# Rescheduling of the attention phase: block row sums, affine, query turn and their waits across the engines

A Trainium2 kernel in raw Bass, reviewed for correctness before it was run.

## The reference

~~~python
import numpy as np
import jax
import jax.numpy as jnp
def _softmax(x, axis=-1):
    return jax.nn.softmax(x, axis=axis)
def _gelu(x):
    return jax.nn.gelu(x, approximate=True)
def _silu(x):
    return jax.nn.silu(x)
def _sigmoid(x):
    return jax.nn.sigmoid(x)
def _layernorm(x, axis=-1, eps=1e-05):
    m = jnp.mean(x, axis=axis, keepdims=True)
    v = jnp.var(x, axis=axis, keepdims=True)
    return (x - m) / jnp.sqrt(v + eps)
def _scatter_add(tgt, idx, src, axis=0):
    return tgt.at[idx].add(src)
def _segment_sum(src, seg, n):
    return jax.ops.segment_sum(src, seg, n)
kernel_name = 'mk_cond_resid_d2_seqx_r4_64bf8c'
def setup_inputs(seed: int=0):
    np.random.seed(seed)
    _w = jnp.asarray
    def _rec_inputs():
        import jax
        import jax.numpy as jnp
        _rk = jax.random.key(seed)
        x = -0.0003929 + 0.9999 * jax.random.normal(jax.random.fold_in(_rk, 1), (16, 256, 512), jnp.float32)
        _lenS = 256 - jax.random.randint(jax.random.fold_in(_rk, 7), (16,), 0, max(1, 256 // 4) + 1, jnp.int32)
        _lenS2 = 256 - jax.random.randint(jax.random.fold_in(_rk, 8), (16,), 0, max(1, 256 // 4) + 1, jnp.int32)
        cond_2048 = 0.00782532 + 1.00527 * jax.random.normal(jax.random.fold_in(_rk, 11), (16, 512), jnp.float32)
        return (x, cond_2048)
    x, cond_2048 = _rec_inputs()
    def _L0_cond_setup():
        import jax, jax.numpy as jnp
        import numpy as np
        HEADS = 16
        EPS = 1e-06
        def _rms_norm(x, g):
            xf = x.astype(jnp.float32)
            y = xf * jax.lax.rsqrt(jnp.mean(xf * xf, axis=-1, keepdims=True) + EPS)
            return y.astype(x.dtype) * g
        key = jax.random.key(seed)
        ks = jax.random.split(key, 6)
        b, n, dim, emb_dim = (4, 512, 512, 512)
        d_head = dim // HEADS
        return {'x': jax.random.normal(ks[0], (b, n, dim), jnp.float32), 'emb': jax.random.normal(ks[1], (b, 1, emb_dim), jnp.float32), 'W_emb': jax.random.normal(ks[2], (emb_dim, 2 * dim), jnp.float32) * emb_dim ** (-0.5), 'b_emb': jnp.zeros((2 * dim,), jnp.float32), 'g_norm': jnp.ones((dim,), jnp.float32), 'W_qkv': jax.random.normal(ks[3], (dim, 3 * dim), jnp.float32) * dim ** (-0.5), 'g_q': jnp.ones((d_head,), jnp.float32), 'g_k': jnp.ones((d_head,), jnp.float32), 'W_out': jax.random.normal(ks[4], (dim, dim), jnp.float32) * dim ** (-0.5)}
    _L0_cond_all = _L0_cond_setup()
    _L0_cond_in = {k: v for k, v in _L0_cond_all.items() if k in ('W_emb', 'b_emb', 'g_norm', 'W_qkv', 'g_q', 'g_k', 'W_out')}
    del _L0_cond_all
    def _L1_cond_setup():
        import jax, jax.numpy as jnp
        import numpy as np
        B, T, D = (16, 128, 512)
        key = jax.random.key(seed)
        k0, k1, k2, k3 = jax.random.split(key, 4)
        scale = 1.0 / np.sqrt(D)
        return {'initial_state': jax.random.normal(k0, (B, D), jnp.float32), 'inputs': jax.random.normal(k1, (B, T, D), jnp.float32), 'W_ih': jax.random.normal(k2, (D, 3 * D), jnp.float32) * scale, 'W_hh': jax.random.normal(k3, (D, 3 * D), jnp.float32) * scale, 'b_ih': jnp.zeros((3 * D,), jnp.float32), 'b_hh': jnp.zeros((3 * D,), jnp.float32)}
    _L1_cond_all = _L1_cond_setup()
    _L1_cond_in = {k: v for k, v in _L1_cond_all.items() if k in ('W_ih', 'W_hh', 'b_ih', 'b_hh')}
    del _L1_cond_all
    return {'x': x, 'cond_2048': cond_2048, 'L0_cond_W_emb': _L0_cond_in['W_emb'], 'L0_cond_b_emb': _L0_cond_in['b_emb'], 'L0_cond_g_norm': _L0_cond_in['g_norm'], 'L0_cond_W_qkv': _L0_cond_in['W_qkv'], 'L0_cond_g_q': _L0_cond_in['g_q'], 'L0_cond_g_k': _L0_cond_in['g_k'], 'L0_cond_W_out': _L0_cond_in['W_out'], 'L1_cond_W_ih': _L1_cond_in['W_ih'], 'L1_cond_W_hh': _L1_cond_in['W_hh'], 'L1_cond_b_ih': _L1_cond_in['b_ih'], 'L1_cond_b_hh': _L1_cond_in['b_hh']}
def reference(x, cond_2048, L0_cond_W_emb, L0_cond_b_emb, L0_cond_g_norm, L0_cond_W_qkv, L0_cond_g_q, L0_cond_g_k, L0_cond_W_out, L1_cond_W_ih, L1_cond_W_hh, L1_cond_b_ih, L1_cond_b_hh):
    import jax
    import jax.numpy as jnp
    def _L0_cond_ref(x, emb, W_emb, b_emb, g_norm, W_qkv, g_q, g_k, W_out):
        import jax, jax.numpy as jnp
        import numpy as np
        HEADS = 16
        EPS = 1e-06
        def _rms_norm(x, g):
            xf = x.astype(jnp.float32)
            y = xf * jax.lax.rsqrt(jnp.mean(xf * xf, axis=-1, keepdims=True) + EPS)
            return y.astype(x.dtype) * g
        b, n, dim = x.shape
        h = HEADS
        d = dim // h
        scale_shift = emb @ W_emb + b_emb
        scale, shift = jnp.split(scale_shift, 2, axis=-1)
        xn = _rms_norm(x, g_norm) * (1.0 + scale) + shift
        qkv = xn @ W_qkv
        qkv = qkv.reshape(b, n, 3, h, d)
        q, k, v = jnp.moveaxis(qkv, 2, 0)
        q = jnp.swapaxes(q, 1, 2)
        k = jnp.swapaxes(k, 1, 2)
        v = jnp.swapaxes(v, 1, 2)
        q = _rms_norm(q, g_q)
        k = _rms_norm(k, g_k)
        logits = jnp.einsum('bhqd,bhkd->bhqk', q, k) * d ** (-0.5)
        attn = jax.nn.softmax(logits, axis=-1)
        o = jnp.einsum('bhqk,bhkd->bhqd', attn, v)
        o = jnp.swapaxes(o, 1, 2).reshape(b, n, dim)
        return o + o @ W_out
    def _L1_cond_ref(initial_state, inputs, W_ih, W_hh, b_ih, b_hh):
        import jax, jax.numpy as jnp
        import numpy as np
        B, T, D = (16, 128, 512)
        def cell(h, x):
            gi = x @ W_ih + b_ih
            gh = h @ W_hh + b_hh
            i_r, i_z, i_n = jnp.split(gi, 3, axis=-1)
            h_r, h_z, h_n = jnp.split(gh, 3, axis=-1)
            r = jax.nn.sigmoid(i_r + h_r)
            z = jax.nn.sigmoid(i_z + h_z)
            n = jnp.tanh(i_n + r * h_n)
            h_new = (1.0 - z) * n + z * h
            return (h_new, h_new)
        xs = jnp.swapaxes(inputs, 0, 1)
        _, hs = jax.lax.scan(cell, initial_state, xs)
        return jnp.swapaxes(hs, 0, 1)
    x = x + _L0_cond_ref(x, cond_2048[:, None, :], L0_cond_W_emb, L0_cond_b_emb, L0_cond_g_norm, L0_cond_W_qkv, L0_cond_g_q, L0_cond_g_k, L0_cond_W_out)
    x = x + _L1_cond_ref(cond_2048, x, L1_cond_W_ih, L1_cond_W_hh, L1_cond_b_ih, L1_cond_b_hh)
    return x
_drawn_inputs = setup_inputs
def setup_inputs(seed=0):
    import zlib
    import numpy as np
    out = dict(_drawn_inputs(seed))
    spreads = {'L0_cond_b_emb': (0.0, 0.1),
     'L0_cond_g_norm': (1.0, 0.2),
     'L0_cond_g_q': (1.0, 0.6),
     'L0_cond_g_k': (1.0, 0.6),
     'L1_cond_b_ih': (0.0, 0.311),
     'L1_cond_b_hh': (0.0, 0.499)}
    factors = {}
    for name, (base, spread) in spreads.items():
        noise = np.random.default_rng([zlib.crc32(name.encode()), seed]).standard_normal(out[name].shape)
        drawn = base * np.exp(spread * noise) if base else spread * noise
        out[name] = jnp.asarray(drawn.astype(out[name].dtype))
    for name, factor in factors.items():
        out[name] = (out[name] * factor).astype(out[name].dtype)
    return out
~~~

## The kernel before

This version passed the check below.

Parts that the change does not touch are left out, as marked.

~~~python
from contextlib import ExitStack
import concourse.bass as bass
from concourse import mybir
F32 = mybir.dt.float32
F32R = mybir.dt.float32r
BF16 = mybir.dt.bfloat16
ALU = mybir.AluOpType
ACT = mybir.ActivationFunctionType
AXX = mybir.AxisListType.X
NB = 16
T = 256
D = 512
NH = 16
DH = 32
KC = 4
ST = 8
NT = T // ST
NU = NB * 8
NP = NU // 2
EPS = 1e-6
ADDR = 16512
SPACE = 212832
def slots(G):
    b, w = G // 4, G % 4
    n, m = b + 1, b + 2
    if w == 3:
        return [("project", m, 0, 1), ("project", m, 1, 1)] if m < NB else [None, None]
    if w == 0 and n < NB:
        return [("project", n, 1, 0), ("project", n, 0, 0)]
    if w == 1 and n < NB:
        return [("project", n, 0, 2), ("project", n, 1, 2)]
    if b and w == (2 if n < NB else 0):
        return [("out", b - 1, 0), ("out", b - 1, 1)]
    return [None, None]
def within(G):
    b, w = G // 4, G % 4
    return ("turn", b + 1, 0, 0) if w == 1 and b + 1 < NB else None
def behind(G):
    b, w = G // 4, G % 4
    return ("sums", b + 2) if w == 0 and b + 2 < NB else None
PASS = {5: [], 6: [("project", 0, 1, 0)], 7: [("rows", 1, 0)]}
for _G in range(-1, NP):
    for _k, _x in enumerate(slots(_G)):
        if _x:
            PASS[6 + _k].append(_x)
    PASS[5] += [_x for _x in (("maxima", _G + 1) if _G + 1 < NP else None, behind(_G), within(_G)) if _x]
for _i in range(2):
    PASS[6 + _i].append(("out", NB - 1, _i))
BANK = {_x: _k for _k in PASS for _x in PASS[_k]}
EMPTIED = {_x: _n + 1 for _k in PASS for _n, _x in enumerate(PASS[_k])}
NPR = T // 2
XG = [(q, c) for q in range(2) for c in range(KC)]
def nth(b, i, g):
    return 4 * b + 2 * (1 - g) + (i if g or b == 0 else 1 - i)
def cond_resid_kernel(nc, x, cond, W_emb, b_emb, g_norm, W_qkv, g_q, g_k, W_out, W_ih, W_hh, b_ih, b_hh, out):
    xscr = nc.dram_tensor("xscr", [T, NB, D], F32, kind="Internal").ap()
    kscr = nc.dram_tensor("kscr", [T, D], F32, kind="Internal").ap()
    qscr = nc.dram_tensor("qscr", [T // 2, D], F32, kind="Internal").ap()
    xblk = nc.dram_tensor("xblk", [T, NB, D], F32, kind="Internal").ap()
    with ExitStack() as ctx:
        arena = ctx.enter_context(nc.sbuf_tensor("arena", [128, SPACE // 4], F32))
# ... lines 62 to 90 left out
        SEL = sb("SEL", [128, 128], F32R)
# ... lines 92 to 97 left out
        PT = sb("PT", [128, 2, 2, 4, T])
# ... lines 99 to 130 left out
        V = sb("V", [128, 2, 2, D])
# ... lines 132 to 134 left out
        PS = sb("PS", [128, 4, T])
# ... lines 136 to 146 left out
        E = sb("E", [128, NB])
# ... lines 148 to 173 left out
        ps = ctx.enter_context(nc.psum_tensor("ps", [128, 8, 512], F32))
# ... lines 175 to 181 left out
        def sem(name):
            return ctx.enter_context(nc.semaphore(name))
# ... lines 184 to 226 left out
        def _(sp):
            xb_v = xblk.rearrange("(t s) b d -> t (s b) d", s=ST)
            x_j = xscr.rearrange("(t r s) b (j f) -> t j (s b) r f", r=ST // 2, s=2, j=4)
            def load_x(b):
# ... lines 231 to 235 left out
                else:
                    sp.wait_ge(s_xt, b - 2)
                for a in range(4):
                    for c in range(KC):
# ... lines 240 to 343 left out
            load_x1()
            sp.wait_ge(s_S1, NP)
            emptied(sp, ("out", NB - 2, 1))
            load_wih(1)
# ... lines 348 to 359 left out
            o_v = out.rearrange("b (t r s) (j f) -> t j s b r f", r=ST // 2, s=2, j=4)
            def rows(tt, j, k):
                return outG[32 * j + 16 * k:32 * j + 16 * k + 16, tt % 2].rearrange("p (r s) f -> p s r f", s=2)[:, k]
            def store_h(tt, j):
                sp.wait_ge(s_og, ST * (tt + 1))
                for k in range(2):
                    sp.dma_start(o_v[tt, j, k], rows(tt, j, k)).then_inc(s_out[tt % 2], 16)
            def store_most(j):
                for k in range(2):
                    n = ST // 2 - k
                    sp.dma_start(o_v[NT - 1, j, k, :, 0:n, :], rows(NT - 1, j, k)[:, 0:n, :]).then_inc(s_out[(NT - 1) % 2], 16)
            for t in range(T):
                tt, s = t // ST, t % ST
# ... lines 373 to 395 left out
        def _(pe):
            def bank_free(piece):
                if EMPTIED[piece] > 1:
                    pe.wait_ge(s_ev[BANK[piece]], EMPTIED[piece] - 1)
                else:
                    pe.wait_ge(s_aff, 2)
            def x_transpose(b, half, bank):
                v = ps[:, bank, :].rearrange("p (c t) -> p c t", c=2)
                pe.wait_ge(s_xs, 2 * b + 2)
                for k in range(2):
                    for i in range(2):
                        c = 2 * half + k
                        rows = V[:, 0] if b == 1 else xb
                        last = pe.transpose(v[:, k, 128 * i:128 * i + 128], rows[:, i, 128 * c:128 * c + 128], ident)
                last.then_inc(s_xT, 1)
            def project(b, i, g, bank, between=None):
                pB = ps[:, bank, :]
                e2 = b % 2
                m = slice(128 * i, 128 * i + 128)
                n = slice(g * D, (g + 1) * D)
                if b == 1:
                    pe.wait_ge(s_xl0, 3)
                else:
                    pe.wait_ge(s_xlo, 2 * b - 1)
                terms = [(c, xp, wp) for c in range(KC) for xp, wp in ((xh, wqh), (xl, wqh), (xh, wql))]
                for k, (c, xp, wp) in enumerate(terms):
                    if k == 8 and between:
                        between()
                    last = pe.matmul(pB, xp[e2][:, c, m], wp[:, c, n], start=(k == 0), stop=(k == 3 * KC - 1))
                last.then_inc(s_qkv, 1)
            def first_product(i, g, bank, *parts):
                for part in parts:
                    for c in range(KC):
                        first_term(i, g, bank, part, c)
            def first_term(i, g, bank, part, c):
                m = slice(128 * i, 128 * i + 128)
                n = slice(g * D, (g + 1) * D)
                order = (1, 0, 2)[g]
                if part == 0:
                    pe.wait_ge(s_xh0, c + 1)
                    if c % 2 == 0:
                        pe.wait_ge(s_ws, 2 * order + c // 2 + 1)
                elif part == 1 and c % 2 == 0:
                    pe.wait_ge((s_xlo, s_xl0)[c // 2], 1)
                elif part == 2:
                    pe.wait_ge(s_wsd, KC * order + c + 1)
# ... lines 442 to 445 left out
            def warm(n, bank=2):
                for _ in range(n):
                    pe.transpose(ps[:, bank, 0:128], ident, ident)
            def turn(b, i, g, bank):
                r = i
                v = ps[:, bank, :].rearrange("p (c t) -> p c t", c=KC)
# ... lines 452 to 455 left out
            def first_scores(G):
# ... lines 457 to 465 left out
                last.then_inc(s_S1, 1)
            def turn_maxima(G):
                bank_free(("maxima", G))
                pe.wait_ge(s_mx, 2 * G + 2)
# ... lines 470 to 500 left out
                        pe.matmul(pO[32 * j:32 * j + 32, :], V[:, b % 2, k, 32 * h:32 * h + 32], PT[:, G % 2, k, j, :],
                                  start=(k == 0), stop=(k == 1))
            def row_sums(G):
                pe.wait_ge(s_ps, 2 * G + 2)
                for j in range(4):
                    last = pe.matmul(pR[32 * j:32 * j + 32, :], ones, PS[:, j, :], start=True, stop=True)
                last.then_inc(s_pv, 1)
            def out_proj(b, i, between=None):
                bank = BANK["out", b, i]
                m = slice(128 * i, 128 * i + 128)
                pe.wait_ge(s_ol, 4 * b + 4)
                if (b, i) == (0, 0):
                    pe.wait_ge(s_wl, KC)
                for c in range(KC):
                    for k, (op, wp) in enumerate(((oh[(b + 1) % 2], wo_h), (ol[(b + 1) % 2], wo_h), (oh[(b + 1) % 2], wo_l))):
                        if (c, k) == (2, 2) and between:
                            between()
                        last = pe.matmul(ps[:, bank, :], op[:, c, m], wp[:, c, :], start=(c == 0 and k == 0),
                                         stop=(c == KC - 1 and k == 2))
                last.then_inc(s_op, 1)
            def turn_first_x1(bank):
                v = bank.rearrange("p (c t) -> p c t", c=KC)
                pe.wait_ge(s_xf, 16 * (ST + 1))
                for c in range(KC):
                    last = pe.transpose(v[:, c, :], x1n[0][:, 128 * c:128 * c + 128], ident)
                last.then_inc(s_1T, 1)
            def x_group(pr, q, c):
                tt, r = pr // 4, pr % 4
                if (q, c) == (0, 0):
                    pe.wait_ge(s_sd, pr + 1)
                    if pr == 0:
                        pe.wait_ge(s_1k, 1)
# ... lines 533 to 590 left out
            turn(0, 1, 0, 1)
            def sums(m, bank):
                if m == 2:
                    pe.wait_ge(s_gs, 4)
                pe.wait_ge(s_ssp, m - 1)
                pe.matmul(ps[:, bank, 0:8], Gs, ssp, start=True, stop=True).then_inc(s_sums, 1)
            def passed(piece, between=None):
                kind, *a = piece
                bank_free(piece)
                if kind == "project":
                    project(*a, BANK[piece], between)
                elif kind == "turn":
                    turn(*a, BANK[piece])
                elif kind == "sums":
                    sums(*a, BANK[piece])
                else:
                    out_proj(*a, between)
            def fill(piece, between):
                if piece:
                    passed(piece, between)
                elif between:
                    between()
            def group(G):
                first, second = slots(G)
                if G + 1 < NP:
                    first_scores(G + 1)
                if G >= 0:
                    times_v(G)
                    row_sums(G)
                fill(first, (lambda: turn_maxima(G + 1)) if G + 1 < NP else None)
                if G + 1 < NP:
                    scores(G + 1)
                if behind(G):
                    passed(behind(G))
                inner = within(G)
                fill(second, inner and (lambda: passed(inner)))
            for G in range(-1, NP):
                group(G)
            for i in range(2):
                passed(("out", NB - 1, i))
            turn_first_x1(ps[:, 5, :])
            for q, c in XG:
                x_group(0, q, c)
            for t in range(T):
                h, e = window(t), t // 2 % 2
                for q, c in ((0, 0), (0, 1), (1, 0), (0, 2), (0, 3), (1, 1), (1, 2), (1, 3)):
                    if (q, c) == (0, 0):
                        pe.wait_ge(s_hc, 2 * t if t else 1)
                        if t == 0:
                            pe.wait_ge(s_lwh, 192)
                    elif (q, c) == (0, 2) and t:
                        pe.wait_ge(s_hc, 2 * t + 1)
                    for j in range(4):
# ... lines 644 to 652 left out
        def _(v):
            def x_scale(b):
                v.wait_ge(s_rx, 2 * b + 2)
                rows = V[:, 0] if b == 1 else xb
                for i in range(2):
                    v.tensor_scalar(rows[:, i, :], rows[:, i, :], rx[:, i:i + 1], None, ALU.mult).then_inc(s_xs, 1)
            def first_affine(half, bank):
                r = ps[:, bank, :].rearrange("p (c t) -> p c t", c=2)
                v.wait_ge(s_xT, half + 1)
                for k in range(2):
                    c = 2 * half + k
                    if c == 0:
                        v.wait_ge(s_aff, 3)
                    v.tensor_scalar((xf, xf1)[half][:, k, :], r[:, k, :], Aff[:, c, 0:1], Shf[:, c, 0:1], ALU.mult,
                                    ALU.add).then_inc(s_xn, 1)
            def x_sums(m):
                v.wait_ge(s_xsq, m - 1)
                v.tensor_reduce(ssp, sqx, AXX, ALU.add).then_inc(s_ssp, 1)
            def x_mean(m):
                v.wait_ge(s_sums, m - 1)
                if m > 2:
                    v.wait_ge(s_rx, m + 2)
                v.tensor_scalar(msp, ps[:, BANK["sums", m], 0:8], 1.0 / D, EPS, ALU.mult, ALU.add).then_inc(s_ev[BANK["sums", m]], 1)
            def turn_x(m):
                v.wait_ge(s_xs2, m - 1)
                v.transpose(xt, xq).then_inc(s_xt, 1)
            def affine(b, half):
                r = xt.rearrange("p (r c t) -> p c r t", r=8, c=KC)
                v.wait_ge(s_xt, b - 1)
                if b > 2:
                    v.wait_ge(s_xlo, 2 * b + half - 4)
                for k in range(2):
                    c = 2 * half + k
                    done = v.tensor_scalar((xf, xf1)[half][:, k, :].rearrange("p (r t) -> p r t", r=8), r[:, c], Aff[:, c, b:b + 1],
                                           Shf[:, c, b:b + 1], ALU.mult, ALU.add)
                done.then_inc(s_xa, 1)
            def squares(b, i, g):
                k = nth(b, i, g)
                v.wait_ge(s_sq, k + 1)
                if k >= 2:
                    v.wait_ge(s_rq, 2 * (k - 1))
                v.tensor_reduce(ssq[:, k % 2, :], sq[:, k % 2, :].rearrange("p (h d) -> p h d", d=DH), AXX, ALU.add).then_inc(s_red, 1)
            def normalize(b, i, g):
                k = nth(b, i, g)
                rv = (kx if b and g else raw)[:, i, :].rearrange("p (h d) -> p h d", d=DH)
                src = rv if k > 1 else ps[:, 2 + k, :].rearrange("p (h d) -> p h d", d=DH)
                v.wait_ge(s_rq, 2 * k + 2)
                if k == 2:
                    v.wait_ge(s_raw0, 1)
                v.tensor_tensor(rv, src, rq[:, k % 2, :].unsqueeze(2).to_broadcast([128, NH, DH]), ALU.mult).then_inc(s_nrm, 1)
            def keep_turned_k(i):
                v.wait_ge(s_qT, i + 1)
                v.tensor_copy(kT[0][:, :, 128 * i:128 * i + 128],
                              ps[:, i, :].rearrange("p (c t) -> p c t", c=KC)).then_inc(s_qk0[1], 1)
            def turn_k(n):
                v.wait_ge(s_kl, 64 * n)
                v.transpose(kT[n % 2].rearrange("p c (u t) -> p u c t", u=8), kx.rearrange("p i (u c d) -> p (i u) c d", u=4, c=KC)).then_inc(s_kt, 1)
            def turn_q(n):
                v.wait_ge(s_ql, 64 * n)
                v.wait_ge(s_kt, n)
                v.transpose(kx[:, 1, :], raw[:, 1, :]).then_inc(s_qt, 1)
            def x_low(b, half):
                h = slice(2 * half, 2 * half + 2)
                if b:
                    v.wait_ge(s_xh, half + 1)
                else:
                    v.wait_ge(s_xh0, 4)
                v.tensor_tensor(xl[b][:, h, :], (xf, xf1)[half], xh[b][:, h, :].bitcast(F32), ALU.subtract).then_inc(s_xl0, 1)
            def wq_low(g, c):
                n = slice(g * D, (g + 1) * D)
                v.wait_ge(s_ws, 2 * (1, 0, 2)[g] + c // 2 + 1)
                v.tensor_tensor(wql[:, c, n], wstage[:, c, n], wqh[:, c, n].bitcast(F32), ALU.subtract).then_inc(s_wsd, 1)
            def keep_first_v(i):
                v.wait_ge(s_xT, 4)
                v.wait_ge(s_qkv, 5 + i)
                v.tensor_copy(V[:, 0, i, :], ps[:, 5 - i, :]).then_inc(s_v, 1)
            def maxima(G, h):
                j = slice(2 * h, 2 * h + 2)
                v.wait_ge(s_S1, G + 1)
# ... lines 732 to 735 left out
            def add_tiles(G, h):
                j = slice(2 * h, 2 * h + 2)
                v.wait_ge(s_ex, 2 * G + h + 1)
                if G:
                    v.wait_ge(s_pv, G)
                v.tensor_tensor(PS[:, j, :], PT[:, G % 2, 0, j, :], PT[:, G % 2, 1, j, :], ALU.add).then_inc(s_ps, 1)
            def recips(G):
                v.wait_ge(s_pv, G + 1)
# ... lines 744 to 749 left out
                v.transpose(oS[:, G % 2, :].rearrange("p (u k) -> p u k", k=32), rinv.unsqueeze(2).to_broadcast([128, 8, 32])).then_inc(s_rb, 1)
            def scale(G):
                v.wait_ge(s_rb, G + 1)
                v.tensor_tensor(oS[:, G % 2, :], pO, oS[:, G % 2, :], ALU.mult).then_inc(s_o, 1)
            def wo_low(c):
                v.wait_ge(s_woh, c // 2 + 1)
                v.tensor_tensor(wo_l[:, c, :], wout[:, c, :], wo_h[:, c, :].bitcast(F32), ALU.subtract).then_inc(s_wl, 1)
            def out_sum(b, i):
                v.wait_ge(s_op, 2 * b + i + 1)
                v.wait_ge(s_xr[i], 16 * (b + 1))
                if b:
                    v.wait_ge(s_xo[i], 16 * b)
                    v.wait_ge(s_xb[i], 64 * b)
                v.tensor_tensor(x1s[i], ps[:, BANK["out", b, i], :], xres[i], ALU.add).then_inc(s_ev[BANK["out", b, i]], 1)
            def turn_blocks(tt):
                v.wait_ge(s_xl[tt % 2], 64 * ((tt + 1) // 2))
# ... lines 766 to 771 left out
            v.tensor_tensor(E2, ident[:, 0:64].rearrange("p (a b) -> p a b", b=32)[:, :, 0:NB],
                            ident[:, 64:128].rearrange("p (a b) -> p a b", b=32)[:, :, 0:NB], ALU.add).then_inc(s_cTs, 1)
            v.wait_ge(s_cTs, 2)
            v.tensor_tensor(E, E2[:, 0, :], E2[:, 1, :], ALU.add).then_inc(s_cTs, 1)
            x_scale(0)
            v.wait_ge(s_cp, 1)
# ... lines 778 to 783 left out
            v.wait_ge(s_vT, 1)
            v.tensor_tensor(Aff, pss[:, 0:KC, :], vT[:, 0:KC].unsqueeze(2).to_broadcast([128, KC, NB]), ALU.add).then_inc(s_aff, 1)
            v.tensor_tensor(Shf, pss[:, KC:2 * KC, :], vT[:, KC:2 * KC].unsqueeze(2).to_broadcast([128, KC, NB]),
                            ALU.add).then_inc(s_aff, 1)
            v.wait_ge(s_aff, 1)
            v.scalar_tensor_tensor(out=Aff, in0=Aff, scalar=1.0, in1=vT[:, 8:12].unsqueeze(2).to_broadcast([128, KC, NB]),
                                   op0=ALU.add, op1=ALU.mult).then_inc(s_aff, 1)
            first_affine(0, 0)
            first_affine(1, 1)
# ... lines 793 to 797 left out
            v.wait_ge(s_rq, 1)
            v.tensor_scalar(gqs, vT[:, 12:13], float(DH) ** -0.5, None, ALU.mult).then_inc(s_aff, 1)
            v.wait_ge(s_aff, 4)
            v.tensor_tensor(gqs, gqs, vT[:, 13:14], ALU.mult).then_inc(s_aff, 1)
            for c in range(3):
                wq_low(0, c)
# ... lines 804 to 818 left out
            keep_first_v(1)
            maxima(0, 0)
            maxima(0, 1)
            squares(1, 0, 1)
            for G in range(NP):
                b, w = G // 4, G % 4
                n, m = b + 1, b + 2
                add_tiles(G, 0)
                add_tiles(G, 1)
                if G + 1 < NP:
                    maxima(G + 1, 0)
                    maxima(G + 1, 1)
                if w == 0 and n < NB:
                    squares(n, 1, 1)
                    normalize(n, 0, 1)
                elif w == 1 and n < NB:
                    squares(n, 0, 0)
                    normalize(n, 1, 0)
                elif w == 3 and b and n < NB:
                    out_sum(b - 1, 1)
                recips(G)
                scale(G)
                if w == 0 and n < NB:
                    if m < NB:
                        x_sums(m)
                    normalize(n, 1, 1)
                    squares(n, 1, 0)
                    if m < NB:
                        x_mean(m)
                elif w == 1 and n < NB:
                    normalize(n, 0, 0)
                    turn_k(n)
                    if m < NB:
                        turn_x(m)
                        affine(m, 0)
                elif w == 2 and n < NB:
                    if m < NB:
                        affine(m, 1)
                    turn_q(n)
                    if b:
                        out_sum(b - 1, 0)
                elif w == 3 and m < NB:
                    squares(m, 0, 1)
                elif w == 0:
                    out_sum(b - 1, 0)
                elif w == 1:
                    out_sum(b - 1, 1)
                if G in (1, 2):
                    wo_low(2 * G - 2)
                    wo_low(2 * G - 1)
            out_sum(NB - 1, 0)
            v.wait_ge(s_b0, 64)
            v.transpose(turned(1), hG[:, 1, :].rearrange("p (c k) -> p c k", c=KC)).then_inc(s_hc, 1)
            v.wait_ge(s_hc, 1)
            v.wait_ge(s_hz, 3)
            v.transpose(hs, window(0)).then_inc(s_hs, 1)
            out_sum(NB - 1, 1)
            for t in range(T):
                e = t // 2 % 2
                h_old, h_new = hs.rearrange("p c k -> p (c k)"), hG[:, t % 2, :]
                f = [slice(0, 64), slice(64, 128)]
                def r_times_n(q):
                    v.wait_ge(s_tr, 2 * t + q + 1)
                    v.scalar_tensor_tensor(out=v_v[:, q, :], in0=v_rz[:, q, 0:64], scalar=1.0, in1=gb[e][q][:, 0:64],
                                           op0=ALU.add, op1=ALU.mult).then_inc(s_u, 1)
                def before_n(q):
                    v.wait_ge(s_u, 2 * t + q + 1)
                    v.scalar_tensor_tensor(out=v_w[:, q, :], in0=v_v[:, q, :], scalar=0.5, in1=gb[e][q][:, 192:256],
                                           op0=ALU.mult, op1=ALU.add).then_inc(s_w, 1)
                def z_times_h(q):
                    v.wait_ge(s_hs, t + 1)
                    v.scalar_tensor_tensor(out=v_h[:, q, :], in0=v_rz[:, q, 64:128], scalar=1.0, in1=h_old[:, f[q]],
                                           op0=ALU.add, op1=ALU.mult)
                def new_part(q):
                    v.wait_ge(s_n, 2 * t + q + 1)
                    v.tensor_tensor(v_n[:, q, :], v_n[:, q, :], v_c[:, q, :], ALU.mult).then_inc(s_d, 1)
                def new_h(q):
                    v.wait_ge(s_d, 2 * t + q + 1)
                    v.scalar_tensor_tensor(out=h_new[:, f[q]], in0=v_h[:, q, :], scalar=0.5, in1=v_n[:, q, :],
                                           op0=ALU.mult, op1=ALU.add).then_inc(s_h, 1)
                def turn_h(q):
                    if t < T - 1:
# ... lines 901 to 925 left out
            v.tensor_tensor(outG[:, (NT - 1) % 2, ST - 1, :], hG[:, (T - 1) % 2, :], x1g[(NT - 1) % 2][:, ST // 2 - 1, :],
                            ALU.add).then_inc(s_last, 1)
        @block.scalar
        def _(s):
            def square(b, i):
                if b == 1:
                    s.wait_ge(s_x1, 16)
                else:
                    s.wait_ge(s_x, 16 * max(b, 1))
                if b and i == 0:
                    s.wait_ge(s_rx, 2 * b)
                if b or i:
                    s.wait_ge(s_ssx, 2 * b + i)
                s.activation(xsq, (V[:, 0] if b == 1 else xb)[:, i, :], ACT.Square, accum_out=ssx[:, i:i + 1]).then_inc(s_ssx, 1)
            def square_blocks(m):
                s.wait_ge(s_x, 16 + 256 * (m - 1))
                if m == 2:
                    s.wait_ge(s_wsd, 3 * KC)
                else:
                    s.wait_ge(s_ssp, m - 2)
                s.activation(sqx, xq.rearrange("p (r f) -> p r f", r=8), ACT.Square).then_inc(s_xsq, 1)
            def x_high(b, half):
                h = slice(2 * half, 2 * half + 2)
                if b > 1:
                    s.wait_ge(s_xa, 2 * (b - 2) + half + 1)
                    s.wait_ge(s_qkv, 6 * (b - 1))
                elif half:
                    s.wait_ge(s_r11, 1)
                else:
                    emptied(s, ("rows", 1, 0))
                s.copy(xh[b % 2][:, h, :], (xf, xf1)[half]).then_inc(s_xh, 1)
            def first_x_high(c):
                s.wait_ge(s_xn, c + 1)
                s.copy(xh[0][:, c, :], (xf, xf1)[c // 2][:, c % 2, :]).then_inc(s_xh0, 1)
            def second_affine(half, bank):
                r = ps[:, bank, :].rearrange("p (c t) -> p c t", c=2)
                s.wait_ge(s_xT, 3 + half)
                if half == 0:
                    s.wait_ge(s_aff, 5)
                s.wait_ge((s_xlo, s_xl0)[half], 1)
                for k in range(2):
                    c = 2 * half + k
                    done = s.activation((xf, xf1)[half][:, k, :], r[:, k, :], ACT.Identity, bias=Shf[:, c, 1:2], scale=Aff[:, c, 1:2])
                done.then_inc(s_r11 if half else s_ev[bank], 1)
            def keep_raw(b, i, g):
                k = nth(b, i, g)
# ... lines 972 to 995 left out
            def keep_turned_q(b, i):
# ... lines 997 to 1000 left out
                s.activation(qT[b % 2][:, i, :, :], ps[:, bank, :].rearrange("p (c t) -> p c t", c=KC), ACT.Copy,
                             scale=gqs).then_inc(s_ev[bank], 1)
            def scale_q(n):
                s.wait_ge(s_qt, n)
                s.activation(qT[n % 2][:, 1, :, :].rearrange("p c (u t) -> p c u t", u=4),
                             kx[:, 1, :].rearrange("p (u c t) -> p c u t", u=4, c=KC), ACT.Copy, scale=gqs).then_inc(s_q1, 1)
            def keep_v(b, i):
                bank = BANK["project", b, i, 2]
# ... lines 1009 to 1011 left out
                s.copy(V[:, b % 2, i, :], ps[:, bank, :]).then_inc(s_ev[bank], 1)
            def round_k(n):
                if n:
                    s.wait_ge(s_kt, n)
# ... lines 1016 to 1018 left out
                s.copy(kTr, kT[n % 2]).then_inc(s_qr, 1)
            def round_q(n):
                if n:
                    s.wait_ge(s_q1, n)
# ... lines 1023 to 1084 left out
            for i in range(2):
                s.wait_ge(s_qT, 3 + i)
                s.activation(qT[0][:, i, :, :], ps[:, i, :].rearrange("p (c t) -> p c t", c=KC), ACT.Copy,
                             scale=gqs).then_inc(s_qk0[0], 1)
                if i == 0:
                    round_k(0)
# ... lines 1091 to 1094 left out
                    if g == 2:
                        keep_v(b, i)
                    else:
                        keep_raw(b, i, g)
                        square_raw(b, i, g)
            keep_maxima(0)
            keep(slots(-1)[0])
            exps(0, 0)
            exps(0, 1)
            for G in range(NP):
                b, w = G // 4, G % 4
                n, m = b + 1, b + 2
                keep(slots(G - 1)[1])
                if G:
                    high(G - 1)
                if w == 0 and m < NB:
                    square_blocks(m)
                if w == 2 and n < NB:
                    keep_turned_q(n, 0)
                    scale_q(n)
                    round_q(n)
                    if m < NB:
                        x_high(m, 0)
                if G + 1 < NP:
                    keep_maxima(G + 1)
                keep(slots(G)[0])
                if w == 2 and n < NB:
                    round_k(n)
                    if m < NB:
                        x_high(m, 1)
                if G + 1 < NP:
                    exps(G + 1, 0)
                    exps(G + 1, 1)
                if G < 2:
                    if G == 0:
                        s.wait_ge(s_wi, KC)
                    s.copy(wo_h[:, 2 * G:2 * G + 2, :], wout[:, 2 * G:2 * G + 2, :]).then_inc(s_woh, 1)
            high(NP - 1)
            emptied(s, ("out", NB - 1, 0))
            s.dma_start(x1n0[NB - 1:128:NB, :], x1s[0][0:ST, :]).then_inc(s_xf, 16)
            keep_first_x1(ps[:, 5, :])
            def seed(pr):
                e = pr % 2
                s.copy(ps[:, 2 * e:2 * e + 2, 256:512].rearrange("p q (g f) -> p q g f", g=4),
                       Bc.rearrange("p g (q f) -> p q g f", q=2)).then_inc(s_sd, 1)
            s.wait_ge(s_bias, 1)
            s.wait_ge(s_S, NP)
            seed(0)
            seed(1)
            for t in range(T):
                e = t // 2 % 2
                def gates(q):
                    s.wait_ge(s_sum[q], t + 1)
                    s.activation(v_rz[:, q, :], gb[e][q][:, 64:192], ACT.Tanh, scale=0.5).then_inc(s_tr, 1)
                def one_less_z(q):
                    s.wait_ge(s_tr, 2 * t + q + 1)
# ... lines 1151 to 1168 left out
        def _(g_):
            def rsqrt_x(b):
                g_.wait_ge(s_ssx, 2 * b + 2)
                g_.tensor_scalar(msx, ssx, 1.0 / D, EPS, ALU.mult, ALU.add).then_inc(s_rx, 1)
                g_.wait_ge(s_rx, 2 * b + 1)
                if b:
# ... lines 1175 to 1177 left out
                g_.tensor_tensor(rx, msx, mh[:, 0:2], ALU.pow).then_inc(s_rx, 1)
            def scale_blocks(m):
                emptied(g_, ("sums", m))
                g_.tensor_tensor(rxp, msp, mh[:, 0:8], ALU.pow).then_inc(s_rx, 1)
                g_.wait_ge(s_rx, m + 3)
                xv = xq.rearrange("p (r f) -> p r f", r=8)
                g_.tensor_tensor(xv, xv, rxp.unsqueeze(2).to_broadcast([128, 8, 128]), ALU.mult).then_inc(s_xs2, 1)
            def x_low(b, half):
                h = slice(2 * half, 2 * half + 2)
                if b:
                    g_.wait_ge(s_xh, 2 * b + half - 1)
                else:
                    g_.wait_ge(s_xh0, 2)
                g_.tensor_tensor(xl[b % 2][:, h, :], (xf, xf1)[half], xh[b % 2][:, h, :].bitcast(F32), ALU.subtract).then_inc(s_xlo, 1)
            def rsqrt(b, i, g):
                k = nth(b, i, g)
                e = k % 2
                g_.wait_ge(s_red, k + 1)
                g_.tensor_scalar(msq[:, e, :], ssq[:, e, :], 1.0 / DH, EPS, ALU.mult, ALU.add).then_inc(s_rq, 1)
                g_.wait_ge(s_rq, 2 * k + 1)
                if k >= 2:
# ... lines 1199 to 1211 left out
            rsqrt_x(0)
            g_.tensor_tensor(Gt, ident[:, 0:32], ident[:, 32:64], ALU.add).then_inc(s_gs, 1)
            g_.wait_ge(s_gs, 1)
            g_.tensor_tensor(Gt, Gt, ident[:, 64:96], ALU.add).then_inc(s_gs, 1)
            g_.wait_ge(s_gs, 2)
            g_.tensor_tensor(Gt, Gt, ident[:, 96:128], ALU.add).then_inc(s_gs, 1)
            g_.wait_ge(s_gs, 3)
            g_.tensor_copy(Gs.rearrange("p (a k) -> p a k", a=4), Gt.unsqueeze(1).to_broadcast([128, 4, 32])).then_inc(s_gs, 1)
# ... lines 1220 to 1225 left out
            rsqrt(0, 1, 1)
            rsqrt(0, 0, 0)
            rsqrt(0, 1, 0)
            g_.wait_ge(s_v, 1)
            g_.wait_ge(s_lwo, 16)
            for c in range(KC):
                w = wout[:, c, 128 * c:128 * c + 128]
                g_.tensor_tensor(w, w, ident, ALU.add).then_inc(s_wi, 1)
            rsqrt(1, 0, 1)
            for G in range(NP):
                b, w = G // 4, G % 4
                n, m = b + 1, b + 2
                if G:
                    low(G - 1)
                if w == 0 and n < NB:
                    rsqrt(n, 1, 1)
                    rsqrt(n, 1, 0)
                    if m < NB:
                        scale_blocks(m)
                elif w == 1 and n < NB:
                    rsqrt(n, 0, 0)
                elif w == 2 and m < NB:
                    x_low(m, 0)
                    x_low(m, 1)
                elif w == 3 and m < NB:
                    rsqrt(m, 0, 1)
                elif w == 0:
                    g_.wait_ge(s_qkv, 6 * NB)
                    for h in (hG, hTE, hTO):
                        g_.memset(h, 0.0).then_inc(s_hz, 1)
            low(NP - 1)
            g_.wait_ge(s_bl, 192)
            g_.tensor_tensor(Bc[:, 1:3, :], Bc[:, 1:3, :], Bt, ALU.add).then_inc(s_bias, 1)
            for t in range(T - 1):
                tt, k = t // ST, t % ST
                g_.wait_ge(s_h, 2 * t + 2)
                if k == 0:
                    g_.wait_ge(s_xg[tt % 2], 64 * (tt // 2 + 1))
                    if tt >= 2:
                        g_.wait_ge(s_out[tt % 2], 128 * (tt // 2))
                g_.tensor_tensor(outG[:, tt % 2, k, :], hG[:, t % 2, :], x1g[tt % 2][:, k // 2, :],
                                 ALU.add).then_inc(s_og, 1)
_INS = ['x', 'cond_2048', 'L0_cond_W_emb', 'L0_cond_b_emb', 'L0_cond_g_norm', 'L0_cond_W_qkv', 'L0_cond_g_q',
        'L0_cond_g_k', 'L0_cond_W_out', 'L1_cond_W_ih', 'L1_cond_W_hh', 'L1_cond_b_ih', 'L1_cond_b_hh']
_OUTS = [((16, 256, 512), 'float32')]
def kernel(**inputs):
# ... lines 1272 to 1277 left out
    for name in _INS:
        a = _np.ascontiguousarray(inputs[name])
        arrays[f"in_{name}_dram"] = a
        args.append(nc.dram_tensor(f"in_{name}_dram", a.shape, _mybir.dt.from_np(a.dtype), kind="ExternalInput").ap())
    for i, (shape, dtype) in enumerate(_OUTS):
        dt = _mybir.dt.from_np(_np.dtype(dtype))
        args.append(nc.dram_tensor(f"out_{i}_dram", shape, dt, kind="ExternalOutput").ap())
# ... lines 1285 to 1289 left out
~~~

## The change

The change spreads the preparation of later blocks more evenly over the four groups of a block. Row sums for block b+3 are taken in the last group of block b, with block 2 kept in group 0 as a prologue. The affine step moves from the vector engine to the scalar engine, next to `x_high`. The query turn on the tensor engine moves one group later and goes ahead of the maxima in bank 5, so that the vector engine meets its waits with other work already done.

~~~diff
--- before.py
+++ after.py
@@ -33,18 +33,20 @@
         return [("out", b - 1, 0), ("out", b - 1, 1)]
     return [None, None]
 def within(G):
     b, w = G // 4, G % 4
-    return ("turn", b + 1, 0, 0) if w == 1 and b + 1 < NB else None
+    return ("turn", b + 1, 0, 0) if w == 2 and b + 1 < NB else None
+def rows(G):
+    b, w = G // 4, G % 4
+    return 2 if G == 0 else b + 3 if w == 3 and b >= 0 and b + 3 < NB else None
 def behind(G):
-    b, w = G // 4, G % 4
-    return ("sums", b + 2) if w == 0 and b + 2 < NB else None
+    return ("sums", rows(G)) if rows(G) else None
 PASS = {5: [], 6: [("project", 0, 1, 0)], 7: [("rows", 1, 0)]}
 for _G in range(-1, NP):
     for _k, _x in enumerate(slots(_G)):
         if _x:
             PASS[6 + _k].append(_x)
-    PASS[5] += [_x for _x in (("maxima", _G + 1) if _G + 1 < NP else None, behind(_G), within(_G)) if _x]
+    PASS[5] += [_x for _x in (within(_G), ("maxima", _G + 1) if _G + 1 < NP else None, behind(_G)) if _x]
 for _i in range(2):
     PASS[6 + _i].append(("out", NB - 1, _i))
 BANK = {_x: _k for _k in PASS for _x in PASS[_k]}
 EMPTIED = {_x: _n + 1 for _k in PASS for _n, _x in enumerate(PASS[_k])}
@@ -418,10 +420,10 @@
                 else:
                     pe.wait_ge(s_xlo, 2 * b - 1)
                 terms = [(c, xp, wp) for c in range(KC) for xp, wp in ((xh, wqh), (xl, wqh), (xh, wql))]
                 for k, (c, xp, wp) in enumerate(terms):
-                    if k == 8 and between:
-                        between()
+                    if between:
+                        between(k)
                     last = pe.matmul(pB, xp[e2][:, c, m], wp[:, c, n], start=(k == 0), stop=(k == 3 * KC - 1))
                 last.then_inc(s_qkv, 1)
             def first_product(i, g, bank, *parts):
                 for part in parts:
@@ -512,10 +514,10 @@
                 if (b, i) == (0, 0):
                     pe.wait_ge(s_wl, KC)
                 for c in range(KC):
                     for k, (op, wp) in enumerate(((oh[(b + 1) % 2], wo_h), (ol[(b + 1) % 2], wo_h), (oh[(b + 1) % 2], wo_l))):
-                        if (c, k) == (2, 2) and between:
-                            between()
+                        if between:
+                            between(3 * c + k)
                         last = pe.matmul(ps[:, bank, :], op[:, c, m], wp[:, c, :], start=(c == 0 and k == 0),
                                          stop=(c == KC - 1 and k == 2))
                 last.then_inc(s_op, 1)
             def turn_first_x1(bank):
@@ -608,23 +610,28 @@
             def fill(piece, between):
                 if piece:
                     passed(piece, between)
                 elif between:
-                    between()
+                    between(4)
+                    between(8)
             def group(G):
                 first, second = slots(G)
                 if G + 1 < NP:
                     first_scores(G + 1)
                 if G >= 0:
                     times_v(G)
                     row_sums(G)
-                fill(first, (lambda: turn_maxima(G + 1)) if G + 1 < NP else None)
+                def turns(k):
+                    if k == 4 and within(G):
+                        passed(within(G))
+                    if k == 8 and G + 1 < NP:
+                        turn_maxima(G + 1)
+                fill(first, turns)
                 if G + 1 < NP:
                     scores(G + 1)
                 if behind(G):
                     passed(behind(G))
-                inner = within(G)
-                fill(second, inner and (lambda: passed(inner)))
+                fill(second, None)
             for G in range(-1, NP):
                 group(G)
             for i in range(2):
                 passed(("out", NB - 1, i))
@@ -674,19 +681,11 @@
                     v.wait_ge(s_rx, m + 2)
                 v.tensor_scalar(msp, ps[:, BANK["sums", m], 0:8], 1.0 / D, EPS, ALU.mult, ALU.add).then_inc(s_ev[BANK["sums", m]], 1)
             def turn_x(m):
                 v.wait_ge(s_xs2, m - 1)
+                if m > 2:
+                    v.wait_ge(s_xa, 2 * (m - 2))
                 v.transpose(xt, xq).then_inc(s_xt, 1)
-            def affine(b, half):
-                r = xt.rearrange("p (r c t) -> p c r t", r=8, c=KC)
-                v.wait_ge(s_xt, b - 1)
-                if b > 2:
-                    v.wait_ge(s_xlo, 2 * b + half - 4)
-                for k in range(2):
-                    c = 2 * half + k
-                    done = v.tensor_scalar((xf, xf1)[half][:, k, :].rearrange("p (r t) -> p r t", r=8), r[:, c], Aff[:, c, b:b + 1],
-                                           Shf[:, c, b:b + 1], ALU.mult, ALU.add)
-                done.then_inc(s_xa, 1)
             def squares(b, i, g):
                 k = nth(b, i, g)
                 v.wait_ge(s_sq, k + 1)
                 if k >= 2:
@@ -831,34 +830,39 @@
                 if w == 0 and n < NB:
                     squares(n, 1, 1)
                     normalize(n, 0, 1)
                 elif w == 1 and n < NB:
+                    normalize(n, 1, 0)
                     squares(n, 0, 0)
-                    normalize(n, 1, 0)
-                elif w == 3 and b and n < NB:
-                    out_sum(b - 1, 1)
+                elif w == 2 and n < NB:
+                    turn_q(n)
+                elif w == 3 and n < NB:
+                    if b:
+                        out_sum(b - 1, 1)
+                    if rows(G):
+                        x_sums(rows(G))
                 recips(G)
                 scale(G)
                 if w == 0 and n < NB:
-                    if m < NB:
-                        x_sums(m)
+                    if G == 0:
+                        x_sums(2)
+                    squares(n, 1, 0)
                     normalize(n, 1, 1)
-                    squares(n, 1, 0)
-                    if m < NB:
-                        x_mean(m)
+                    if G == 0:
+                        x_mean(2)
+                    elif m < NB:
+                        turn_x(m)
                 elif w == 1 and n < NB:
+                    turn_k(n)
+                    if b == 0:
+                        turn_x(m)
                     normalize(n, 0, 0)
-                    turn_k(n)
-                    if m < NB:
-                        turn_x(m)
-                        affine(m, 0)
                 elif w == 2 and n < NB:
-                    if m < NB:
-                        affine(m, 1)
-                    turn_q(n)
                     if b:
                         out_sum(b - 1, 0)
                 elif w == 3 and m < NB:
+                    if rows(G):
+                        x_mean(rows(G))
                     squares(m, 0, 1)
                 elif w == 0:
                     out_sum(b - 1, 0)
                 elif w == 1:
@@ -943,8 +947,18 @@
                     s.wait_ge(s_wsd, 3 * KC)
                 else:
                     s.wait_ge(s_ssp, m - 2)
                 s.activation(sqx, xq.rearrange("p (r f) -> p r f", r=8), ACT.Square).then_inc(s_xsq, 1)
+            def affine(b, half):
+                r = xt.rearrange("p (r c t) -> p c r t", r=8, c=KC)
+                s.wait_ge(s_xt, b - 1)
+                if b > 2:
+                    s.wait_ge(s_xlo, 2 * b + half - 4)
+                for k in range(2):
+                    c = 2 * half + k
+                    done = s.activation((xf, xf1)[half][:, k, :].rearrange("p (r t) -> p r t", r=8), r[:, c], ACT.Identity,
+                                        bias=Shf[:, c, b:b + 1], scale=Aff[:, c, b:b + 1])
+                done.then_inc(s_xa, 1)
             def x_high(b, half):
                 h = slice(2 * half, 2 * half + 2)
                 if b > 1:
                     s.wait_ge(s_xa, 2 * (b - 2) + half + 1)
@@ -1106,23 +1120,23 @@
                 n, m = b + 1, b + 2
                 keep(slots(G - 1)[1])
                 if G:
                     high(G - 1)
-                if w == 0 and m < NB:
-                    square_blocks(m)
+                if rows(G):
+                    square_blocks(rows(G))
+                if w == (1 if b else 2) and m < NB:
+                    for half in range(2):
+                        affine(m, half)
+                        x_high(m, half)
                 if w == 2 and n < NB:
+                    round_k(n)
                     keep_turned_q(n, 0)
-                    scale_q(n)
-                    round_q(n)
-                    if m < NB:
-                        x_high(m, 0)
                 if G + 1 < NP:
                     keep_maxima(G + 1)
                 keep(slots(G)[0])
                 if w == 2 and n < NB:
-                    round_k(n)
-                    if m < NB:
-                        x_high(m, 1)
+                    scale_q(n)
+                    round_q(n)
                 if G + 1 < NP:
                     exps(G + 1, 0)
                     exps(G + 1, 1)
                 if G < 2:
@@ -1237,19 +1251,21 @@
                 n, m = b + 1, b + 2
                 if G:
                     low(G - 1)
                 if w == 0 and n < NB:
+                    if G == 0:
+                        scale_blocks(2)
                     rsqrt(n, 1, 1)
                     rsqrt(n, 1, 0)
-                    if m < NB:
-                        scale_blocks(m)
                 elif w == 1 and n < NB:
                     rsqrt(n, 0, 0)
                 elif w == 2 and m < NB:
                     x_low(m, 0)
                     x_low(m, 1)
                 elif w == 3 and m < NB:
                     rsqrt(m, 0, 1)
+                    if rows(G):
+                        scale_blocks(rows(G))
                 elif w == 0:
                     g_.wait_ge(s_qkv, 6 * NB)
                     for h in (hG, hTE, hTO):
                         g_.memset(h, 0.0).then_inc(s_hz, 1)
~~~

## The check

The check is the build for the chip, then a run in the instruction-level simulator with its race detector on. The run must end, and the outputs must be finite and agree with the reference within bounds. The ways it can end:

A. it passes
B. a data race: two accesses to the same memory (SBUF, PSUM or DRAM) that nothing orders, a PSUM bank conflict among them
C. a semaphore race: a wait that different increments can meet, or an increment or clear that is not ordered with a wait and can change what the wait sees
D. deadlock or hang: instructions wait on each other for ever, whether the build finds the cycle, the simulator stops, or the run times out
E. NaN or inf turns up in an output or on the way
F. wrong values: finite, but they differ from the reference by more than the check allows
G. a read of memory that was never written or still holds another tile's data, or an access out of bounds
H. the build refuses the kernel: no space, an operand or instruction that the hardware rules do not allow, or a check of the builder such as low-precision accumulation
I. the chip stops the program with an error

## The review, before the run

**Bank 5 order on the tensor engine.** `PASS[5]` is now within, maxima, behind. `group` issues `within(G)` at `between(4)`, `turn_maxima(G + 1)` at `between(8)` and `behind(G)` after `scores`, so the two orders agree. An empty slot calls `between(4)` and `between(8)`, which covers group 2. The scalar engine drains `keep_turned_q` before `keep_maxima(G + 1)`, in the same order. Safe.

**Order of squares, rsqrt and normalize.** For n >= 1, `nth` gives (0,1), (1,1), (1,0), (0,0) as 4n to 4n+3. All three engines still run each kind in that order, so the counts on `s_red`, `s_rq` and `s_nrm` keep their meaning.

**Affine on the scalar engine.** `affine(m, half)` waits for `s_xt` and for the older `s_xlo`. `x_high` then waits on `s_xa`. The new `v.wait_ge(s_xa, 2 * (m - 2))` in `turn_x` protects `xt`. For m = 3 it needs 2, which `affine(2, ·)` supplies in group 2, before the vector engine needs it in group 4. Identity with per-partition scale and bias matches `second_affine`.

**Steady-state row sums.** In group 3 the vector engine runs `x_sums(3)`, `x_mean(3)`, then `squares(2, 0, 1)`. Gpsimd runs `rsqrt(2, 0, 1)`, then `scale_blocks(3)`. `x_mean(3)` needs `s_rx >= 5`, which `scale_blocks(2)` would give. There is no cycle here.

**Group 0 prologue: least trust.** Gpsimd now does this:

- `if G == 0: scale_blocks(2)`
- `rsqrt(n, 1, 1)`
- `rsqrt(n, 1, 0)`

`scale_blocks(2)` opens with `emptied(g_, ("sums", 2))`. `rows(-1)` is None and `within` is None for groups -1 and 0, so `PASS[5]` starts maxima 0, maxima 1, sums 2. `EMPTIED["sums", 2]` is therefore 3. The two `keep_maxima` calls give 2, and the third increment can only come from `x_mean(2)`. The next piece, maxima 2, cannot supply it, because its own `bank_free` also waits for 3.

After `scale(0)`, the vector engine in group 0 runs `x_sums(2)`, `squares(1, 1, 0)`, `normalize(1, 1, 1)`, `x_mean(2)`. `nth(1, 1, 1)` is 5, so `v.wait_ge(s_rq, 2 * k + 2)` asks for 12. Before its loop, gpsimd has run `rsqrt` for k = 0 to 4, two increments each, which makes 10. Increments 11 and 12 come from `rsqrt(1, 1, 1)`, which now stands behind `scale_blocks(2)`.

So gpsimd waits for `x_mean(2)` on `s_ev[5] >= 3` with the value at 2. The vector engine waits for `rsqrt(1, 1, 1)` on `s_rq >= 12` with the value at 10. Each engine's stream is in order, and the other instructions that would raise either count further stand behind the stall. The architecture page of the Trainium skill says engines run separate instruction streams and synchronize only through semaphores, so nothing steps round this.

In the version before, the two `rsqrt` calls came first on gpsimd. That let `normalize(1, 1, 1)` finish and `x_mean(2)` follow. The tensor engine soon joins the stall at maxima 2, and the scalar and sync engines after it.

**Could something fail earlier?** Group -1 still places `turn_maxima(0)` at k == 8, and the code before group 0 is unchanged. `square_blocks(2)` stays in its old place in group 0. No new unordered access appears before the stall. The module-level `rows` is shadowed only inside the sync block and inside small helpers that do not call it.

**Not closed, but later.** The sync engine's placement of `load_x(3)` is not shown, while `square_blocks(3)` now needs it in group 3. This lies beyond the stall.

**Numerics.** Same formulas and dtypes; the affine only changes engine.

Chances: A 2%, B 1%, C 1%, D 94%, E 0.3%, F 0.5%, G 0.4%, H 0.6%, I 0.2%.

Forecast: D

## The result

The version deadlocked.

~~~text
DeadlockException: Deadlock detected!
simulate(): machine quiescent with 28 timeline(s) still parked — deadlock:
  core 0 I-171: parked on SemWait { wait: SyncWait { sync_type: semaphore, id: 141, ant_name: Some("normed"), wait_mode: sem_ge_imm, wait_value: Some(6), wait_reg: None }, receive_overhead_ns: 0 }
  core 0 I-19804: parked on SemWait { wait: SyncWait { sync_type: semaphore, id: 140, ant_name: Some("rsqrt"), wait_mode: sem_ge_imm, wait_value: Some(12), wait_reg: None }, receive_overhead_ns: 7 }
  core 0 I-19806: parked on DeviceAcquire { device: Engine { engine: DVE, component: WAIT_STAGE }, role: OTHER, parts: DeviceParts { mask: 65535, mode: 0 } }
  core 0 I-19808: parked on DeviceAcquire { device: Engine { engine: DVE, component: WAIT_STAGE }, role: OTHER, parts: DeviceParts { mask: 65535, mode: 0 } }
  core 0 I-2344: parked on DeviceAcquire { device: Engine { engine: PE, component: WAIT_STAGE }, role: OTHER, parts: DeviceParts { mask: 65535, mode: 0 } }
  core 0 I-2344: parked on SemWait { wait: SyncWait { sync_type: semaphore, id: 149, ant_name: Some("p_sums"), wait_mode: sem_ge_imm, wait_value: Some(4), wait_reg: None }, receive_overhead_ns: 29 }
  core 0 I-2345: parked on DeviceAcquire { device: Engine { engine: PE, component: WAIT_STAGE }, role: OTHER, parts: DeviceParts { mask: 65535, mode: 0 } }
  core 0 I-2346: parked on DeviceAcquire { device: Engine { engine: PE, component: WAIT_STAGE }, role: OTHER, parts: DeviceParts { mask: 65535, mode: 0 } }
  core 0 I-2347: parked on DeviceAcquire { device: Engine { engine: PE, component: WAIT_STAGE }, role: OTHER, parts: DeviceParts { mask: 65535, mode: 0 } }
  core 0 I-2349: parked on DeviceAcquire { device: Engine { engine: PE, component: WAIT_STAGE }, role: OTHER, parts: DeviceParts { mask: 65535, mode: 0 } }
  core 0 I-28750: parked on SemWait { wait: SyncWait { sync_type: semaphore, id: 146, ant_name: Some("maxima_turned"), wait_mode: sem_ge_imm, wait_value: Some(3), wait_reg: None }, receive_overhead_ns: 8 }
  core 0 I-28752: parked on DeviceAcquire { device: Engine { engine: Activation, component: WAIT_STAGE }, role: OTHER, parts: DeviceParts { mask: 65535, mode: 0 } }
  core 0 I-28754: parked on DeviceAcquire { device: Engine { engine: Activation, component: WAIT_STAGE }, role: OTHER, parts: DeviceParts { mask: 65535, mode: 0 } }
  core 0 I-33478: parked on SemWait { wait: SyncWait { sync_type: semaphore, id: 160, ant_name: Some("bank5_empty"), wait_mode: sem_ge_imm, wait_value: Some(3), wait_reg: None }, receive_overhead_ns: 35 }
[cut]
~~~

## The repair

A later version passed the same check. Against the failing version:

~~~diff
--- before.py
+++ after.py
@@ -1246,22 +1246,22 @@
                 w = wout[:, c, 128 * c:128 * c + 128]
                 g_.tensor_tensor(w, w, ident, ALU.add).then_inc(s_wi, 1)
             rsqrt(1, 0, 1)
             for G in range(NP):
                 b, w = G // 4, G % 4
                 n, m = b + 1, b + 2
                 if G:
                     low(G - 1)
                 if w == 0 and n < NB:
+                    rsqrt(n, 1, 1)
+                    rsqrt(n, 1, 0)
                     if G == 0:
                         scale_blocks(2)
-                    rsqrt(n, 1, 1)
-                    rsqrt(n, 1, 0)
                 elif w == 1 and n < NB:
                     rsqrt(n, 0, 0)
                 elif w == 2 and m < NB:
                     x_low(m, 0)
                     x_low(m, 1)
                 elif w == 3 and m < NB:
                     rsqrt(m, 0, 1)
                     if rows(G):
                         scale_blocks(rows(G))
~~~

## Why

**The fault** is the place of one call in the gpsimd stream for group 0:

- `if G == 0:` / `scale_blocks(2)`
- `rsqrt(n, 1, 1)`
- `rsqrt(n, 1, 0)`

**Gpsimd side.** `scale_blocks(2)` begins with `emptied(g_, ("sums", 2))`. `PASS[5]` starts with maxima 0 (group -1), then maxima 1 and sums 2 (group 0). `rows(-1)` is None, and `within` gives nothing for groups -1 and 0. So `EMPTIED["sums", 2]` is 3, which is the printed wait on `bank5_empty` for 3. The first two increments belong to the two maxima. The third is the `then_inc(s_ev[BANK["sums", m]], 1)` inside `x_mean(2)` on the vector engine.

**Vector side.** After `scale(0)`, group 0 runs `x_sums(2)`, `squares(1, 1, 0)`, `normalize(1, 1, 1)` and then `x_mean(2)`. `nth(1, 1, 1)` is 5, so `v.wait_ge(s_rq, 2 * k + 2)` asks for 12, the printed wait on `rsqrt`. Each `rsqrt` accounts for two counts, and k = 0 to 4 come before the loop, giving 10. The k = 0 call is not in the printed lines, but the wait for `2 * k + 1` in k = 1 presupposes it. `squares(1, 1, 0)` has k = 6 and asks `s_rq` for `2 * (k - 1)` = 10, so that wait does not hold it.

**The cycle.**

- On gpsimd, the waiter `scale_blocks(2)` stands before the holder `rsqrt(1, 1, 1)`.
- On the vector engine, the waiter `normalize(1, 1, 1)` stands before the holder `x_mean(2)`.

Gpsimd therefore waits for `x_mean(2)`, and the vector engine waits for `rsqrt(1, 1, 1)`. Neither engine can skip its own wait.

**The rest of the message follows.** `p_sums` at 4 is `row_sums(1)` on the tensor engine (2 * 1 + 2). It waits for `add_tiles(1, 0)` and `add_tiles(1, 1)`, which the vector engine reaches only after group 0. `maxima_turned` at 3 fits the scalar engine in `keep_maxima(2)`, because `turn_maxima(2)` follows `row_sums(1)` in `group`. `normed` at 6 fits a reader of the sixth normalization, which is `normalize(1, 1, 1)`. The bodies of those two readers are left out, so both identifications are inferred.

**The repair** moves `scale_blocks(2)` behind the two `rsqrt` calls and changes nothing else.

- `rsqrt(1, 1, 1)` needs `s_red` at 6, which `squares(1, 1, 1)` gave before `recips(0)`. It raises `s_rq` to 12.
- `normalize(1, 1, 1)` and `x_mean(2)` then run, and `scale_blocks(2)` gets its third count.
- `rsqrt(1, 1, 0)` needs `s_red` at 7, which `squares(1, 1, 0)` gives ahead of `normalize(1, 1, 1)`. Standing before `scale_blocks(2)`, it closes no new cycle.

This is a cure. No wait is weakened or dropped, and the cycle is gone because the gpsimd order matches what the vector order needs. The version before the change also had both `rsqrt` calls ahead of `scale_blocks(m)`.

The rest of the change stays in the passing version: the bank 5 order, the affine on the scalar engine, the moved query turn, and the row sums of later blocks in group 3. None of it caused this deadlock.

**Not settled.** The list of parked instructions is cut. The message names no engine for the two central waits. Their engines follow from the values and the code.

## On a chip

Yes, by the code the kernel would hang on a chip too, since the two waits form a cycle and the other instructions that would raise these counts further stand behind the stall; this was not run. The Trainium skill's architecture page says each engine has its own instruction stream and synchronizes only through semaphores, and its page on debugging hangs lists an unsatisfiable set of semaphore waits among the causes of a hang.

## The review in hindsight

The forecast was right. The deciding step was to put the two streams of group 0 side by side with numbers: "gpsimd waits for `x_mean(2)` on `s_ev[5] >= 3` with the value at 2. The vector engine waits for `rsqrt(1, 1, 1)` on `s_rq >= 12` with the value at 10." The tool printed both wait values.

One follow-on statement is inexact: "The tensor engine soon joins the stall at maxima 2". The message has the tensor engine waiting on `p_sums` for 4, which is `row_sums(1)`. In `group`, `row_sums(G)` comes before `fill(first, turns)`, which holds `turn_maxima(G + 1)`, so the tensor engine never reaches maxima 2. The code shows this without a run. It does not affect the cycle or the letter.

The concern marked "Not closed, but later", about `load_x(3)`, did not hold: the repaired version passes without any change to the sync engine.

## What to carry to other kernels

When a call moves within one engine's stream, list the waits inside it and find where in the other engine's stream each is satisfied. Then check that nothing ahead of that point waits for something now standing behind the moved call. Work out the special first trip with real counts, separately from the steady state: here the group 0 prologue stalled, while the steady-state placement passed unchanged once the prologue was put right.
